# A change to a kernel

A Trainium2 kernel in raw Bass. Each change is traced through the code before it is run; then its result is given, and at the end why.

## The inputs

From the reference program:

~~~python
kernel_name = 'mk_adaln_d2_jaxref_r4_4881b5'
~~~

The reference program's inputs, by name, type and shape:

~~~text
L0_attn_query: float32 [4, 1024, 256]
L0_attn_Wq: float32 [256, 256]
L0_attn_bq: float32 [256]
L0_attn_Wk: float32 [256, 256]
L0_attn_bk: float32 [256]
L0_attn_Wv: float32 [256, 256]
L0_attn_bv: float32 [256]
L0_attn_Wo: float32 [256, 256]
L0_attn_bo: float32 [256]
L0_attn_conv_w: float32 [16, 16, 3]
L0_attn_conv_b: float32 [16]
L0_ffn_W_fc: float32 [1024, 256]
L0_ffn_W_proj: float32 [256, 1024]
L0_c: float32 [4, 256]
L0_wmod: float32 [256, 1536]
L1_attn_Wq: float32 [256, 256]
L1_attn_bq: float32 [256]
L1_attn_Wk: float32 [256, 256]
L1_attn_bk: float32 [256]
L1_attn_Wv: float32 [256, 256]
L1_attn_bv: float32 [256]
L1_attn_Wu: float32 [256, 256]
L1_attn_bu: float32 [256]
L1_attn_Wo: float32 [256, 256]
L1_attn_bo: float32 [256]
L1_attn_scale: float32 [256]
L1_ffn_Wg: float32 [256, 8]
L1_ffn_W1: float32 [8, 256, 512]
L1_ffn_W2: float32 [8, 256, 512]
L1_ffn_W3: float32 [8, 512, 256]
L1_c: float32 [4, 256]
L1_wmod: float32 [256, 1536]
~~~

## The kernel

This version passes the check below. Parts that the changes do not touch are left out, as marked.

~~~python
from contextlib import ExitStack
import numpy as np
import concourse.bass as bass
from concourse import mybir
ALU = mybir.AluOpType
ACT = mybir.ActivationFunctionType
AX = mybir.AxisListType.X
F32 = mybir.dt.float32
F32R = mybir.dt.float32r
F16 = mybir.dt.float16
BF16 = mybir.dt.bfloat16
U32 = mybir.dt.uint32
I32 = mybir.dt.int32
P = 128
# ... lines 15 to 33 left out
def adaln_two_layer_kernel(nc, query, Wq0, bq0, Wk0, bk0, Wv0, bv0, Wo0, bo0, conv_w, conv_b, W_fc, W_proj, c0, wmod0,
                           Wq1, bq1, Wk1, bk1, Wv1, bv1, Wu1, bu1, Wo1, bo1, scale1, Wg, W1, W2, W3, c1, wmod1, out):
    B, S, E = query.shape
    H0, _, KS = conv_w.shape
# ... lines 38 to 40 left out
    NX, _, HID = W1.shape
    T = S // P
    C = E // P
    FC = F // P
    HC = HID // P
    G = 2
    TG = T // G
# ... lines 48 to 57 left out
    NG = B * G
    GT = TG * P
    LAYERS = 2
    STEPS, BETA, THRESHOLD = 5, np.float32(0.9), np.float32(1.0)
    TOP = 2
    TINY = 1e-30
    BLK = 2 * P
    REGION = B * S + BLK
    NBK = (TOP * B * S + NX * (BLK - 1)) // BLK
# ... lines 67 to 76 stand in the diff
        def sb(name, shape, dt=F32):
            return ctx.enter_context(nc.sbuf_tensor(name, shape, dt))
        def sem(name):
            return ctx.enter_context(nc.semaphore(name))
# ... lines 81 to 83 left out
        rank_bonus = sb("rank_bonus", [P, NX])
# ... lines 85 to 106 left out
        X = sb("X", [P, T, E])
        MOD = sb("MOD", [P, 2, 6, E])
# ... lines 109 to 118 left out
        KV = [sb(f"KV{i}", [P, C, P]) for i in range(2)]
# ... lines 120 to 127 left out
        top = sb("top", [P, 8, T])
        before = sb("before", [P, P], BF16)
        every = sb("every", [P, P], BF16)
# ... lines 131 to 137 stand in the diff
        KB = 256
# ... lines 139 to 145 stand in the diff
            if len(shape) == 1:
                return flat
            if len(shape) == 2:
                return flat.rearrange("p (a b) -> p a b", b=shape[1])
            if len(shape) == 3:
                return flat.rearrange("p (a b c) -> p a b c", b=shape[1], c=shape[2])
            raise ValueError(shape)
        MODA = MOD[:, :, :, :].rearrange("p l m e -> p (l m) e")[:, 0:2 * (B + 1), :].rearrange(
# ... lines 154 to 180 left out
        Q_hi = at(0, C, S, space=split)
        Q_lo = at(8, C, S, space=split)
        Kt_hi = [at(16 + 8 * i, C, S, space=split) for i in range(2)]
        Kt_lo = [at(32 + 8 * i, C, S, space=split) for i in range(2)]
        Kt = [Hn[:, :, :].rearrange("p (c a) e -> p c (a e)", c=C), hT[:, :, :]]
        hid = at(0, FC, GT)
        T1 = at(16, TG, 4 * E)
        EX = at(32, TG, 2 * E)
        gained = at(32, TG, E)
# ... lines 190 to 202 stand in the diff
        spare = hT[:, :, :].rearrange("p c n -> p (c n)")
        qT = [spare[:, i * E:(i + 1) * E].rearrange("p (c n) -> p c n", c=C) for i in range(3)]
        kT = [spare[:, (3 + i) * E:(4 + i) * E].rearrange("p (c n) -> p c n", c=C) for i in range(3)]
        prod = spare[:, 6 * E:8 * E].rearrange("p (k e) -> p k e", k=2)
# ... lines 207 to 218 stand in the diff
        W3_lo = [at(36 + 8 * s, HC, E, space=split) for s in range(2)]
        x_hi = [at(48 + 2 * s, C, BLK, space=split) for s in range(2)]
# ... lines 221 to 241 stand in the diff
        pv_banks = [ctx.enter_context(nc.psum_tensor(f"pv_bank{i}", [P, 512], F32)) for i in range(2)]
        bank = [score_c[:, 0:512], score_c[:, 512:1024], pv_banks[0][:, :], pv_banks[1][:, :]]
# ... lines 244 to 247 left out
        first_ps = [bank[0], bank[1], wide[0], wide[1]]
        qkv_ps = [bank[0], bank[1]] + wide
        pv_tiles = [b.rearrange("p (k n) -> p k n", n=64)[:, 0:2, 0:VW] for b in bank[2:4]]
# ... lines 251 to 339 left out
        s_blank = sem("s_blank")
# ... lines 341 to 352 left out
        s_w3_hi = sem("s_w3_hi")
        s_w3_lo = sem("s_w3_lo")
# ... lines 355 to 359 left out
        s_gatedx = sem("s_gatedx")
        s_g_hi = sem("s_g_hi")
# ... lines 362 to 370 stand in the diff
        square_weights = [(Wq0, WqT0, None), (Wk0, WkT0, None), (Wv0, WvT0, None), (Wo0, WoT0, None),
                          (Wq1, WqkvuT1, 0), (Wk1, WqkvuT1, 1), (Wv1, WqkvuT1, 2), (Wu1, WqkvuT1, 3),
                          (Wo1, WoT1, None)]
        wt_banks = []
        for i, (_, dst, slot) in enumerate(square_weights):
            blocks = [stage_sq[i][:, oc, ic * P:(ic + 1) * P] for ic in range(C) for oc in range(C)]
            wt_banks.append((blocks, dst[:, :, :] if slot is None else dst[:, :, slot * E:(slot + 1) * E]))
        for ic in range(C):
            for half in range(2):
                blocks = [stage_fc[:, 4 * half + k, ic * P:(ic + 1) * P] for k in range(4)]
                wt_banks.append((blocks, WfcT[:, ic:ic + 1, half * 512:(half + 1) * 512]))
        for pair in range(FC // 2):
# ... lines 383 to 394 left out
        def _(sp):
# ... lines 396 to 411 left out
            def load_batch(b, g):
                tiles = slice(g * TG, (g + 1) * TG)
                sp.dma_start(X[:, tiles, :], x_dram[b, :, tiles, :]).then_inc(s_x, 16)
            def load_mod(b):
                for l in range(2):
                    sp.dma_start(MODV[b % 2][:, l, :, :], mod_rows_dram[l, b, :].rearrange(
                        "(m e) -> m e", e=E).partition_broadcast(P)).then_inc(s_md[b % 2], 16)
            def transpose_probs(t):
                r = t % RINGP
                sp.wait_ge(s_p_lo, t + 1)
                if t >= RINGP:
# ... lines 423 to 429 stand in the diff
                    load_batch((b + 1) % B, g)
                for t in range(b * TILES, (b + 1) * TILES):
# ... lines 432 to 434 left out
            def load_heads(n):
                sp.dma_start(AL[n % 2], group_rows(a_dram, n)).then_inc(s_al[n % 2], 16)
            def load_rows(n):
                sp.dma_start(XB[n % 4], group_rows(x_dram, n)).then_inc(s_xb[n % 4], 16)
            def middle(n):
# ... lines 440 to 443 left out
                if 0 <= done < NG:
                    sp.wait_ge(s_h[3], done + 1)
                    sp.dma_start(group_rows(res_dram, done), XB[done % 4]).then_inc(s_xres, 16)
# ... lines 447 to 451 left out
            def block_weights(k, s, wait):
                e = sp.value_load(table[0:1, 0, bass.ds(k, 1)], min_val=0, max_val=NX - 1)
                if wait:
# ... lines 455 to 458 left out
                return e
            def block_rows(k, s, wait):
# ... lines 461 to 481 stand in the diff
                sp.dma_start(mod_rows_dram[l], mod_rows[:, l, :]).then_inc(s_modst, 16)
            sp.wait_ge(s_modst, 32)
# ... lines 484 to 498 left out
            sp.wait_ge(s_afree, 16 * (B + 1))
            for n in range(-1, NG + 1):
# ... lines 501 to 532 stand in the diff
            nc.gpsimd.affine_select(out=causal[:, :], in_=causal[:, :], compare_op=ALU.is_ge, fill=0.0, base=0,
# ... lines 534 to 539 stand in the diff
            nc.gpsimd.tensor_tensor(before[:, :], causal[:, :], ident[:, :], ALU.subtract)
# ... lines 541 to 555 left out
            def tick(m):
                return nc.gpsimd.tensor_tensor(pool_tick[:, m:m + 1], ident[:, 0:1], ident[:, 0:1], ALU.mult)
# ... lines 558 to 573 left out
            def split_keys(b, h, i):
                for c in range(C):
                    pool.wait_ge(s_kt_hi, b * (H0 * C) + h * C + c + 1)
                    nc.gpsimd.tensor_tensor(Kt_lo[i][:, c, :], Kt[i][:, c, :], Kt_hi[i][:, c, :].bitcast(F32),
                                            ALU.subtract).then_inc(s_kt_lo, 1)
            def split_v(b, h, i):
# ... lines 580 to 586 left out
                nc.gpsimd.tensor_tensor(part[2], V_rest, part[1], ALU.subtract).then_inc(s_vhead, 1)
# ... lines 588 to 607 left out
            tick(3).then_inc(s_zero, 1)
            for n in range(NG + 2):
                if n < NG:
                    for j in range(TG):
                        pool.wait_ge(s_p1sb, n * 2 * TG + 2 * j + 2)
                        nc.gpsimd.tensor_tensor(T1[:, j, :], T1[:, j, :], bqkvu_row[:, :], ALU.add).then_inc(s_t1, 1)
                    nc.gpsimd.drain()
# ... lines 615 to 662 stand in the diff
            pe.wait_ge(s_ident, 1)
# ... lines 664 to 723 left out
            def score_tile(b, h, hs, qt):
                i, lt = hs % 2, hs * T + qt
                if qt == 0:
                    pe.wait_ge(s_kt_lo, b * (H0 * C) + h * C + C)
# ... lines 728 to 737 left out
            def times_v(b, h, hs, qt):
                i, lt, r = hs % 2, hs * T + qt, qt % RINGP
                t = b * TILES + h * T + qt
                if qt == 0:
                    pe.wait_ge(s_vhead, b * H0 + h + 1)
# ... lines 743 to 785 left out
            def heads_out(n):
                pe.wait_ge(s_al[n % 2], 16 * (n // 2 + 1))
                if n >= 2:
                    pe.wait_ge(s_at[1], (n - 1) * TG)
                    pe.wait_ge(s_kv, kv_count((n - 1) * TG - 1 - n % G))
# ... lines 791 to 817 left out
            def project1(n):
                pe.wait_ge(s_hT[2], n * C + C)
                for u in range(2 * TG):
                    j, half = u // 2, u % 2
# ... lines 822 to 866 left out
            def linear_c(n, j):
                t = n * TG + j
                o = bank[t % 2][:, 0:E]
                first = t % T == 0
# ... lines 871 to 910 left out
            def ranks(b):
                pe.wait_ge(s_onehot, b + 1)
                pe.wait_ge(s_spk, min(2 * (b * G + 4), 2 * NG))
# ... lines 914 to 972 left out
            def block_output(k, s, hc, reused):
                if hc == 0:
                    pe.wait_ge(s_w3_lo, k + 1)
                    if reused:
                        pe.wait_ge(s_yo, k - 1)
# ... lines 978 to 984 left out
            def expert_block(k, s, seen, old, last_block):
                block_features(k, s, 2, old > 0)
                if not last_block:
                    block_rows(k + 1, 1 - s, seen, True)
                block_output(k, s, 0, old > 1)
                block_features(k, s, 3, old > 0)
                block_output(k, s, 1, old > 1)
                for i in range(2):
                    if not last_block:
                        block_features(k + 1, 1 - s, i, True)
                    block_output(k, s, 2 + i, old > 1)
# ... lines 996 to 1030 left out
        def _(act):
# ... lines 1032 to 1040 left out
            copy(silu_wide[:, :, :], siluT[:, 0, :, 0:1].to_broadcast([P, C, P])).then_inc(s_silu_wide, 1)
            act.wait_ge(s_first_ps, 1)
            copy(MODA[:, 0, 0, :], wide[0][:, 0:E]).then_inc(s_first_shift, 1)
            def keep_weights(banks):
                for i in banks:
                    out_w = wt_banks[i][1]
                    act.wait_ge(s_wt_ps, i + 1)
                    copy(out_w, bank[i % 4][:, :].rearrange("p (a b) -> p a b", a=out_w.shape[1])).then_inc(s_wt_sb, 1)
            def roots(n, k):
# ... lines 1050 to 1052 left out
                nc.scalar.activation(std[:, 0:TG], ln_var[:, 0:TG], ACT.Exp, scale=-0.5).then_inc(s_std[k], 1)
            def features(n, k, dst):
                for c in range(C):
                    act.wait_ge(s_hT_ps[k], n * C + c + 1)
                    copy(dst[:, c, :], bank[c][:, :]).then_inc(s_hT[k], 1)
            def first_roots(seen):
# ... lines 1059 to 1061 left out
                nc.scalar.activation(std[:, :], ln_var[:, :], ACT.Exp, scale=-0.5).then_inc(s_std0, 1)
# ... lines 1063 to 1070 left out
            def first_tap(h, i, c):
                nc.scalar.activation(Kt[i][:, c, :], K_raw[:, c, 0:S], ACT.Copy,
                                     scale=filt[:, c, bass.ds(h, 1), 0]).then_inc(s_ktap, 1)
            def middle_tap(h):
                nc.scalar.activation(tap_mid, K_raw[:, 0, 1:1 + S], ACT.Copy,
                                     scale=filt[:, 0, bass.ds(h, 1), 1]).then_inc(s_mid, 1)
            def exponentials(b, h, hs, qt):
# ... lines 1078 to 1084 left out
                nc.scalar.activation(P_hi[r], ps, ACT.Copy, scale=PSCALE).then_inc(s_p_hi, 1)
            def attention_head(b, h, hs):
                ahead, i = hs + 2 < H0, hs % 2
# ... lines 1088 to 1107 left out
            def project_out(n, layer):
                for j in range(TG):
# ... lines 1110 to 1112 left out
                    copy(AT[layer][j % 2].rearrange("p a b -> p (a b)"), bank[j % 2][:, 0:E]).then_inc(s_at[layer], 1)
# ... lines 1114 to 1128 left out
            def project1(n):
                for u in range(2 * TG):
                    j, half = u // 2, u % 2
# ... lines 1132 to 1135 left out
                    copy(T1[:, j, half * 512:(half + 1) * 512], bank[u % 2][:, :]).then_inc(s_p1sb, 1)
# ... lines 1137 to 1140 left out
            def elu_exps(n, j):
# ... lines 1142 to 1144 left out
                nc.scalar.activation(EX[:, j, :], EX[:, j, :], ACT.Exp, scale=-1.0).then_inc(s_eluexp, 1)
# ... lines 1146 to 1160 left out
            def linear(n):
# ... lines 1162 to 1172 left out
                nc.scalar.activation(std[:, 0:TG], ln_var[:, 0:TG], ACT.Exp, scale=-0.5).then_inc(s_rms, 1)
            def logits(n):
                features(n, 3, hT3)
                act.wait_ge(s_logit, n + 1)
                copy(gate[0][:, n % G * TG:(n % G + 1) * TG, :],
                     bank[2][:, 0:TG * NX].rearrange("p (t x) -> p t x", x=NX)).then_inc(s_logit_sb, 1)
            def middle(n):
# ... lines 1180 to 1206 left out
                if n >= 2 and n % 2 == 1:
                    act.wait_ge(s_gap, (n - 2) // G + 1)
                    nc.scalar.activation(top[:, 3, :], top[:, 2, :], ACT.Exp).then_inc(s_gexp, 1)
            def rows_hi(k, s):
                act.wait_ge(s_xt, k + 1)
                copy(x_hi[s].rearrange("p c n -> p (c n)"), bank[0][:, :]).then_inc(s_x_hi, 1)
# ... lines 1213 to 1215 left out
            def out_weights_hi(s, seen):
                act.wait_ge(s_w3[s], seen)
                copy(W3_hi[s], W3s[s]).then_inc(s_w3_hi, 1)
            def hidden(k, hc, between, reused):
                n = HC * k + hc
                act.wait_ge(s_hx, n + 1)
                nc.scalar.activation(silu[hc % 2], wide[hc][:, 0:BLK], ACT.Silu).then_inc(s_silux, 1)
# ... lines 1223 to 1226 left out
                copy(G_hi[hc], wide[hc][:, 0:BLK]).then_inc(s_g_hi, 1)
            def nothing():
                return None
            def expert_block(k, s, half_k, old, ahead):
                hidden(k, 2, (lambda: rows_hi(k + 1, 1 - s)) if ahead > 0 else nothing, old > 0)
                hidden(k, 3, (lambda: out_weights_hi(1 - s, half_k * 16 + 16 * (1 + s))) if ahead > 0 else nothing,
                       old > 0)
                if ahead > 0:
                    for i in range(2):
                        hidden(k + 1, i, (lambda: weights_hi(s, i, half_k * 32 + 64)) if ahead > 1 else nothing, True)
            def experts():
# ... lines 1238 to 1243 left out
                for k in range(2):
                    expert_block(k, k, 0, k, 2)
                with act.Fori(1, (NBK - 3) // 2) as pair:
                    for s in range(2):
# ... lines 1248 to 1259 stand in the diff
                for n in range(3):
                    act.wait_ge(s_modps, 3 * l + n + 1)
# ... lines 1262 to 1264 left out
            for g in range(G):
                first_features(0, g)
            with act.Fori(0, B) as b:
# ... lines 1268 to 1290 left out
                with act.Fori(0, 2) as part:
                    for k in range(SPAN):
                        attention_head(b, part * SPAN + (2 + k), 2 + k)
                for h in range(H0 - 2, H0):
                    attention_head(b, h, h)
# ... lines 1296 to 1303 stand in the diff
            for k in range(NBK):
                V_.memset(count[:, k:k + 1], float(k))
            for x in range(NX):
                V_.memset(region[:, x:x + 1], float(x * REGION))
                V_.memset(free_row[:, x:x + 1], float(x * REGION))
            V_.memset(blockdiag[:, :], 0.0)
            for x in range(NX):
                V_.memset(rank_bonus[:, x:x + 1], float(NX - x))
# ... lines 1312 to 1314 left out
            def row(b, l, m, n):
# ... lines 1316 to 1324 left out
            def norm(n, k, dst):
# ... lines 1326 to 1336 left out
                if k == 3 and n >= 4:
                    dve.wait_ge(s_scat, TOP * T * 16 * (n // G - 1))
# ... lines 1339 to 1389 left out
            def largest(b, h, hs, qt):
# ... lines 1391 to 1394 left out
                V_.tensor_scalar(exp_bias[:, i:i + 1], neg_max[:, i:i + 1], convb_row[:, bass.ds(h, 1)],
                                 convb_row[:, bass.ds(h, 1)], ALU.subtract, ALU.add).then_inc(s_max, 1)
            def probs_lo(b, h, hs, qt):
# ... lines 1398 to 1401 left out
                V_.scalar_tensor_tensor(out=P_lo[r], in0=scores[lt % 3][:, :], scalar=PSCALE, in1=P_hi[r],
                                        op0=ALU.mult, op1=ALU.subtract).then_inc(s_p_lo, 1)
            def sums(b, h, qt, whole):
# ... lines 1405 to 1408 left out
                V_.reciprocal(row_inv[:, qt:qt + 2, bass.ds(h, 1)], pv[:, :, 0:1]).then_inc(s_sums, 1)
# ... lines 1410 to 1454 left out
            def project_out(n, layer, dsts, bias):
                for i in range(2):
                    part = XB[n % 4][:, 2 * i:2 * i + 2, :]
                    dve.wait_ge(s_op[layer], n * TG + 2 * i + 2)
                    V_.tensor_tensor(prod, dsts[i].rearrange("p (k e) -> p k e", k=2),
                                     bias[:, :].unsqueeze(1).to_broadcast([P, 2, E]),
                                     ALU.add).then_inc(s_op_used[layer], 1)
# ... lines 1462 to 1466 left out
            def heads_out(n):
                dve.wait_ge(s_xb[n % 4], 16 * (n // 4 + 1))
                dve.wait_ge(s_md[n // G % 2], 32 * (n // G // 2 + 1))
# ... lines 1470 to 1474 left out
            def spikes(n):
                for i in range(2):
# ... lines 1477 to 1486 left out
                    pair = slice(2 * i, 2 * i + 2)
# ... lines 1488 to 1496 left out
            def activate1(n):
# ... lines 1498 to 1501 left out
                for j in range(TG):
                    V_.scalar_tensor_tensor(out=T1[:, j, 0:2 * E], in0=T1[:, j, 0:2 * E], scalar=0.0, in1=EX[:, j, :],
                                            op0=ALU.max, op1=ALU.add).then_inc(s_elu, 1)
                V_.drain()
            def spread(n, j):
# ... lines 1507 to 1512 left out
                for h in range(4):
                    r = slice(32 * h, 32 * h + 32)
                    last = V_.tensor_copy(qexps[t % 2][r, :, h, :], wide[t % 2][r, 0:E].rearrange("p (c n) -> p c n", c=C))
                last.then_inc(s_qexp, 1)
            def sum_key_values(n, j):
                t = n * TG + j
# ... lines 1519 to 1526 stand in the diff
                diag = blockdiag[:, :].unsqueeze(1).to_broadcast([P, C, P])
                if t % T >= 1:
                    V_.tensor_tensor(kv_new[:, :, :], ps, diag, ALU.mult)
                    V_.drain()
                    V_.tensor_tensor(KV[(t + 1) % 2][:, :, :], KV[t % 2][:, :, :], kv_new[:, :, :],
                                     ALU.add).then_inc(s_kv, 1)
                else:
                    V_.tensor_tensor(KV[(t + 1) % 2][:, :, :], ps, diag, ALU.mult).then_inc(s_kv, 1)
                V_.drain()
            def mask(n, j):
                t = n * TG + j
                for c in range(C):
# ... lines 1539 to 1541 left out
                    V_.tensor_tensor(EM[:, c, :, :], bank[2 + c][:, :].rearrange("p (h n) -> p h n", h=4),
                                     causal[:, :].unsqueeze(1).to_broadcast([P, 4, P]), ALU.mult).then_inc(s_em, 1)
# ... lines 1544 to 1567 left out
            def choose(b):
# ... lines 1569 to 1571 left out
                def first_largest(src, one, m):
                    V_.tensor_reduce(top[:, m, :], src, AX, ALU.max)
                    V_.drain()
                    V_.tensor_tensor(eq, src, wide_(m), ALU.is_equal)
# ... lines 1576 to 1578 left out
                    V_.tensor_reduce(top[:, 4, :], eq, AX, ALU.max)
                    V_.drain()
                    V_.tensor_tensor(one, eq, wide_(4), ALU.is_equal)
# ... lines 1582 to 1587 stand in the diff
                V_.tensor_scalar(cmb, one1, -3.0e38, None, ALU.mult)
                V_.drain()
                V_.tensor_tensor(L2, L2, cmb, ALU.add)
                V_.drain()
                first_largest(L2, one2, 1)
                V_.tensor_tensor(top[:, 2, :], top[:, 1, :], top[:, 0, :], ALU.subtract).then_inc(s_gap, 1)
                V_.tensor_tensor(chosen[:, :, :], one1, one2, ALU.add).then_inc(s_onehot, 1)
            def find_places(b):
# ... lines 1596 to 1604 stand in the diff
                V_.drain()
                V_.tensor_tensor(free_row[:, :], free_row[:, :], bank[3][:, T * NX:(T + 1) * NX], ALU.add)
# ... lines 1607 to 1609 left out
                for k, rows in enumerate((eq, cmb)):
                    V_.reduce_sum(place_all[:, b, k * T:(k + 1) * T], rows, AX)
                V_.drain()
                if b > 0:
                    dve.wait_ge(s_scat, TOP * T * 16 * b)
                V_.tensor_copy(place[:, :], place_all[:, b, :]).then_inc(s_place, 1)
# ... lines 1616 to 1632 left out
            def block_table():
# ... lines 1634 to 1656 left out
                V_.reduce_sum(first1, past_rows, AX)
                V_.tensor_scalar(table_f[:, 0, :], past1, float(NX - 1), None, ALU.min)
                V_.drain()
                V_.tensor_tensor(first1, count[:, :], first1, ALU.subtract)
                V_.tensor_scalar(past1, past1, float(REGION), None, ALU.mult)
                V_.drain()
                V_.scalar_tensor_tensor(out=table_f[:, 1, :], in0=first1, scalar=float(BLK), in1=past1,
# ... lines 1664 to 1682 stand in the diff
                                 x_hi[s].rearrange("p c n -> p (c n)").bitcast(F32), ALU.subtract).then_inc(s_x_lo, 1)
            def hidden(k, hc, between=None):
                n = HC * k + hc
                dve.wait_ge(s_silux, n + 1)
                V_.tensor_tensor(wide[hc][:, 0:BLK], wide[hc][:, BLK:2 * BLK], silu[hc % 2],
                                 ALU.mult).then_inc(s_gatedx, 1)
                if between is not None:
# ... lines 1690 to 1732 stand in the diff
            V_.tensor_scalar(filt[:, :, :, :], filt[:, :, :, :], isd, None, ALU.mult)
# ... lines 1734 to 1736 left out
            for m in (1, 4):
                V_.tensor_scalar(m6[:, :, m, :], m6[:, :, m, :], 1.0, None, ALU.add)
# ... lines 1739 to 1752 left out
            with dve.Fori(0, B) as b:
# ... lines 1754 to 1758 left out
                for c in range(C):
                    dve.wait_ge(s_q_hi, b * C + c + 1)
                    V_.tensor_tensor(Q_lo[:, c, :], QT[:, c, :], Q_hi[:, c, :].bitcast(F32),
                                     ALU.subtract).then_inc(s_q_lo, 1)
                for c in range(C):
                    dve.wait_ge(s_kt_hi, b * (H0 * C) + c + 1)
                    V_.tensor_tensor(Kt_lo[0][:, c, :], Kt[0][:, c, :], Kt_hi[0][:, c, :].bitcast(F32),
                                     ALU.subtract).then_inc(s_kt_lo, 1)
                dve.wait_ge(s_modst, 32)
                for u in range(8, 12):
                    j = 2 * (u - 8)
                    dve.wait_ge(s_qkv_ps, b * 12 + u + 1)
                    V_.tensor_tensor(V[:, j:j + 2, :], qkv_ps[u % 6].rearrange("p (k e) -> p k e", k=2),
                                     bv_row[:, :].unsqueeze(1).to_broadcast([P, 2, E]), ALU.add).then_inc(s_v, 1)
# ... lines 1773 to 1777 left out
                with dve.Fori(0, 2) as part:
                    for k in range(SPAN):
                        attention_head(b, part * SPAN + (2 + k), 2 + k)
                for h in range(H0 - 2, H0):
# ... lines 1782 to 1784 left out
                middle(n)
# ... lines 1786 to 1793 stand in the diff
        'L1_attn_bu', 'L1_attn_Wo', 'L1_attn_bo', 'L1_attn_scale', 'L1_ffn_Wg', 'L1_ffn_W1', 'L1_ffn_W2',
# ... lines 1795 to 1814 left out
~~~

## The check

Each version is built for the chip and then run in the instruction-level simulator with its race detector on. The run must end, and the outputs must be finite and agree with the reference within bounds. A version can fail by a data race, a semaphore race, a deadlock, NaN or inf, wrong values, a read of memory that it has not written, or a refusal by the build. The simulator fills memory that was never written with NaN and refuses most reads of bytes that still belong to an earlier tile.

## Change 1, to the kernel above

~~~diff
--- before.py
+++ after.py
@@ -67,10 +67,13 @@
     TRASH = NX * REGION
     ROWS = TRASH + (NBK - TOP * B * S // BLK + 1) * BLK
     BLANKS = ROWS // P
-    assert ROWS % P == 0 and BLANKS <= B * H0 * S // P
+    RW = E + 4
+    SUMS = B * S + P
+    CLEARED = SUMS // P
+    assert ROWS % P == 0 and BLANKS + CLEARED <= B * H0 * S // P
     mod_rows_dram = nc.dram_tensor("mod_rows_scratch", (2, B, NMOD), F32, kind="Internal").ap()
-    routed_dram = nc.dram_tensor("routed_rows_scratch", (ROWS, E), F32, kind="Internal").ap()
-    expert_dram = nc.dram_tensor("expert_rows_scratch", (NBK * BLK, E), F32, kind="Internal").ap()
+    routed_dram = nc.dram_tensor("routed_rows_scratch", (ROWS, RW), F32, kind="Internal").ap()
+    sums_dram = nc.dram_tensor("expert_sums_scratch", (SUMS, E), F32, kind="Internal").ap()
     heads_dram = nc.dram_tensor("heads_scratch", (B, S, E), F32, kind="Internal").ap()
     resid_dram = nc.dram_tensor("residual_scratch", (B, S, E), F32, kind="Internal").ap()
     with ExitStack() as ctx:
@@ -131,7 +134,12 @@
         chosen = sb("chosen", [P, T, NX], BF16)
         place = sb("place", [P, TOP * T], U32)
         place_all = sb("place_all", [P, B, TOP * T])
-        weight_all = sb("weight_all", [P, B, TOP * T])
+        weights = sb("weights", [P, TOP * T])
+        blank = sb("blank", [P, RW])
+        own_row = sb("own_row", [P, T])
+        to_row = sb("to_row", [P, 2, 2], U32)
+        to_weight = sb("to_weight", [P, 2, 2])
+        is_first = sb("is_first", [P, 2])
         region = sb("region", [P, NX])
         free_row = sb("free_row", [P, NX])
         count = sb("count", [P, NBK])
@@ -139,7 +147,7 @@
         work = sb("work", [P, 52 * KB + 16])
         with nc.sbuf_tensor("split", [P, 64 * KB], F32R) as split:
             pass
-        arena = sb("arena", [P, 64 * KB])
+        arena = sb("arena", [P, 64 * KB + 64])
         def at(kib, *shape, space=work):
             n = int(np.prod(shape))
             flat = space[:, int(kib * KB):int(kib * KB) + n]
@@ -190,13 +198,14 @@
         cnt = at(36, TG * E // 2).bitcast(BF16).rearrange("p (t e) -> p t e", e=E)
         qexps = [at(40 + 4 * i, C, 4, P) for i in range(2)]
         O1 = at(48, TG, E)
-        XB = [at(k, TG, E, space=arena) for k in (56, 60, 0, 4)]
+        XB = [at(k, TG, E, space=arena) for k in (56.25, 60.25, 0, 4)]
         EM = at(8, C, 4, P, space=arena)
         NB = at(12, TG, E, space=arena)
-        H3 = [at(16 + 4 * i, TG, E, space=arena) for i in range(4)]
-        hT3 = at(32, C, GT, space=arena)
-        MODV = [MOD[:, :, :, :], at(36, 2 * 6, E, space=arena).rearrange("p (l m) e -> p l m e", l=2)]
-        AL = [at(48 + 4 * i, TG, E, space=arena) for i in range(2)]
+        routed = [at(16 + TG * RW / KB * i, TG, RW, space=arena) for i in range(4)]
+        H3 = [r[:, :, 0:E] for r in routed]
+        hT3 = at(32.25, C, GT, space=arena)
+        MODV = [MOD[:, :, :, :], at(36.25, 2 * 6, E, space=arena).rearrange("p (l m) e -> p l m e", l=2)]
+        AL = [at(48.25 + 4 * i, TG, E, space=arena) for i in range(2)]
         hTa = Hn[:, 0:TG, :].rearrange("p (c a) e -> p c (a e)", c=C)
         AT = [[Hn[:, TG + 2 * layer + i, :].rearrange("p (c n) -> p c n", c=C) for i in range(2)]
               for layer in range(LAYERS)]
@@ -207,12 +216,11 @@
         spare2 = X[:, :, :].rearrange("p t e -> p (t e)")
         gate = [spare2[:, i * T * NX:(i + 1) * T * NX].rearrange("p (t x) -> p t x", x=NX) for i in range(6)]
         relu = [spare2[:, 1024 + i * GT:1024 + (i + 1) * GT] for i in range(2)]
-        blank = KV[0][:, :, :].rearrange("p c n -> p (c n)")
         W12s = [at(8 * s, 2 * C, HID) for s in range(2)]
         W3s = [at(16 + 4 * s, HC, E) for s in range(2)]
-        xrow = [at(24 + 2 * s, 2, E) for s in range(2)]
-        yrow = [at(28 + 2 * s, 2, E) for s in range(2)]
-        silu = [at(32 + i, BLK) for i in range(2)]
+        xrow = [at(24 + 2.125 * s, 2, RW) for s in range(2)]
+        yrow = [at(28.5 + 2 * s, 2, E) for s in range(2)]
+        silu = [at(36 + i, BLK) for i in range(2)]
         W12_hi = [at(16 * s, 2 * C, HID, space=split) for s in range(2)]
         W12_lo = [at(16 * s + 8, 2 * C, HID, space=split) for s in range(2)]
         W3_hi = [at(32 + 8 * s, HC, E, space=split) for s in range(2)]
@@ -221,21 +229,16 @@
         x_lo = [at(52 + 2 * s, C, BLK, space=split) for s in range(2)]
         G_hi = [at(56 + i, BLK, space=split) for i in range(HC)]
         G_lo = [at(60 + i, BLK, space=split) for i in range(HC)]
-        blocks_of = at(34, NX, NX)
-        nblk = at(34.5, NX)
-        upto = at(34.75, NX)
-        past = at(35, NBK, NX)
-        past_rows = at(36.5, NBK, NX)
+        blocks_of = at(33, NX, NX)
+        nblk = at(33.5, NX)
+        upto = at(33.75, NX)
+        past = at(34, NBK, NX)
+        past_rows = at(36, NBK, NX)
         table_f = at(38, 2, NBK)
         table = at(38.5, 2, NBK).bitcast(I32)
-        place_u = at(39, B * TOP * T).bitcast(U32)
         past1 = at(40, NBK)
         first1 = at(40.25, NBK)
-        spots2 = at(40.5, B * TOP * T)
-        shift = at(41, NX - 1, B * TOP * T)
-        RING = 8
-        Yg = at(0, RING * TOP, E)
-        weighed = [at(16 + i, E) for i in range(2)]
+        YB = [at(8 * b, T, E) for b in range(B)]
         XF = [Hn[:, :, :], hT[:, :, :].rearrange("p c (a e) -> p (c a) e", e=E), at(44, T, E), X[:, :, :]]
         gb_rows = MOD[:, 0, 0:B, :]
         score_c = ctx.enter_context(nc.psum_tensor("score_c", [P, 1024], F32))
@@ -362,9 +365,9 @@
         s_g = sem("s_g")
         s_o = sem("s_o")
         s_yo = sem("s_yo")
-        s_ys = [sem(f"s_ys{s}") for s in range(2)]
-        s_yg = [sem(f"s_yg{i}") for i in range(RING)]
-        s_half = sem("s_half")
+        s_meta = sem("s_meta")
+        s_added = sem("s_added")
+        s_sums_in = [sem(f"s_sums_in{b}") for b in range(B)]
         s_fin = sem("s_fin")
         NLOAD = 6 + 2 + 1
         NTABLE = 2 + 8 + 1 + H0
@@ -423,7 +426,10 @@
                     sp.wait_ge(s_pv, t - RINGP + 1)
                 sp.dma_start_transpose(PT_both[r], P_both[r]).then_inc(s_pt[r], 16)
                 if t < BLANKS:
-                    sp.dma_start(routed_dram[t * P:(t + 1) * P, :], blank).then_inc(s_blank, 16)
+                    sp.dma_start(routed_dram[t * P:(t + 1) * P, :], blank[:, :]).then_inc(s_blank, 16)
+                elif t < BLANKS + CLEARED:
+                    r = (t - BLANKS) * P
+                    sp.dma_start(sums_dram[r:r + P, :], blank[:, 0:E]).then_inc(s_blank, 16)
             def attention_batch(b):
                 sp.wait_ge(s_hT0_ps, (b + 1) * G * C)
                 for g in range(G):
@@ -461,21 +467,16 @@
                 row = sp.value_load(table[0:1, 1, bass.ds(k, 1)], min_val=0, max_val=ROWS - BLK)
                 if wait:
                     sp.wait_ge(s_xt, k - 1)
+                    sp.wait_ge(s_meta, k - 1)
                 sp.dma_start(xrow[s], routed_dram[bass.ds(row, BLK), :].rearrange("(t p) e -> p t e", p=P)
                              ).then_inc(s_xr[s], 16)
             def block_out_weights(k, s, e, wait):
                 if wait:
                     sp.wait_ge(s_w3_lo, k - 1)
                 sp.dma_start(W3s[s], W3[e].rearrange("(c p) n -> p c n", p=P)).then_inc(s_w3[s], 16)
-            def store_block(k, s):
-                sp.wait_ge(s_yo, k + 1)
-                sp.dma_start(expert_dram[bass.ds(k * BLK, BLK), :].rearrange("(t p) e -> p t e", p=P),
-                             yrow[s]).then_inc(s_ys[s], 16)
-            def fetch_block(k, s, wait, store):
+            def fetch_block(k, s, wait):
                 e = block_weights(k, s, wait)
                 block_rows(k, s, wait)
-                if store:
-                    store_block(k - 4, s)
                 block_out_weights(k, s, e, wait)
             sp.wait_ge(s_modrow, 1)
             for l in range(2):
@@ -501,32 +502,34 @@
                 middle(n)
             sp.wait_ge(s_scat, B * TOP * T * 16)
             sp.wait_ge(s_table1, 1)
-            fetch_block(0, 0, False, False)
-            fetch_block(1, 1, False, False)
+            fetch_block(0, 0, False)
+            fetch_block(1, 1, False)
             for b in range(B):
                 sp.dma_start(XF[b], res_dram[b]).then_inc(s_fin_in, 16)
             for b in range(B):
                 sp.dma_start(gb_rows[:, b, :],
                              mod_rows_dram[1, b, 5 * E:6 * E].partition_broadcast(P)).then_inc(s_fin_in, 16)
-            fetch_block(2, 0, True, False)
-            fetch_block(3, 1, True, False)
+            fetch_block(2, 0, True)
+            fetch_block(3, 1, True)
             with sp.Fori(2, (NBK - 1) // 2) as pair:
                 for s in range(2):
-                    fetch_block(pair * 2 + s, s, True, True)
-            fetch_block(NBK - 1, 0, True, True)
-            for k in range(NBK - 4, NBK):
-                store_block(k, k % 2)
+                    fetch_block(pair * 2 + s, s, True)
+            fetch_block(NBK - 1, 0, True)
+            sp.wait_ge(s_added, 32 * NBK)
+            for b in range(B):
+                sp.dma_start(YB[b], sums_dram[b * S:(b + 1) * S, :].rearrange("(t p) e -> p t e", p=P)
+                             ).then_inc(s_sums_in[b], 16)
             for b in range(B):
                 for g in range(G):
                     tiles = slice(g * TG, (g + 1) * TG)
-                    sp.wait_ge(s_fin, b * T + (g + 1) * TG)
+                    sp.wait_ge(s_fin, b * G + g + 1)
                     sp.dma_start(out_dram[b, :, tiles, :], XF[b][:, tiles, :]).then_inc(s_out, 16)
             sp.wait_ge(s_out, B * G * 16)
         @block.gpsimd
         def _(pool):
             nc.gpsimd.memset(ident[:, :], 0.0)
             nc.gpsimd.memset(causal[:, :], 1.0)
-            nc.gpsimd.memset(blank, 0.0)
+            nc.gpsimd.memset(blank[:, :], 0.0)
             nc.gpsimd.drain()
             nc.gpsimd.affine_select(out=ident[:, :], in_=ident[:, :], compare_op=ALU.not_equal, fill=1.0, base=0,
                                     pattern=[[-1, P]], channel_multiplier=1)
@@ -534,6 +537,11 @@
                                     pattern=[[1, P]], channel_multiplier=-1)
             nc.gpsimd.drain()
             nc.gpsimd.memset(tiny[:, :], TINY)
+            nc.gpsimd.iota(own_row[:, :], pattern=[[P, T]], base=0, channel_multiplier=1,
+                           allow_small_or_imprecise_dtypes=True)
+            nc.gpsimd.drain()
+            nc.gpsimd.tensor_scalar(blank[:, E:E + 1], own_row[:, 0:1], float(B * S), None, ALU.add)
+            nc.gpsimd.drain()
             nc.gpsimd.memset(eps_ln[:, :], 1e-5).then_inc(s_ident, 1)
             nc.gpsimd.memset(pool_tick[:, :], 0.0)
             nc.gpsimd.memset(every[:, :], 1.0)
@@ -615,48 +623,44 @@
                 if n >= 2 and n % 2 == 1:
                     b = (n - 2) // G
                     if b == 0:
-                        pool.wait_ge(s_blank, 16 * BLANKS)
+                        pool.wait_ge(s_blank, 16 * (BLANKS + CLEARED))
                     pool.wait_ge(s_place, b + 1)
                     for k in range(TOP):
                         for j in range(T):
                             u = k * T + j
                             nc.gpsimd.indirect_dma_start(routed_dram[:, :],
                                                          bass.IndirectOffsetOnAxis(place[:, u:u + 1], 0),
-                                                         H3[(b * G + j // TG) % 4][:, j % TG, :], None
+                                                         routed[(b * G + j // TG) % 4][:, j % TG, :], None
                                                          ).then_inc(s_scat, 16)
             def weights_lo(k, s, i):
                 pool.wait_ge(s_w12_hi, 2 * k + i + 1)
                 part = slice(C * i, C * i + C)
                 nc.gpsimd.tensor_tensor(W12_lo[s][:, part, :], W12s[s][:, part, :], W12_hi[s][:, part, :].bitcast(F32),
                                         ALU.subtract).then_inc(s_w12_lo, 1)
-            def out_weights_lo(k, s):
-                pool.wait_ge(s_w3_hi, k + 1)
-                nc.gpsimd.tensor_tensor(W3_lo[s], W3s[s], W3_hi[s].bitcast(F32), ALU.subtract).then_inc(s_w3_lo, 1)
-            def block_split(k, s):
-                out_weights_lo(k + 1, 1 - s)
+            def add_block(k, s):
+                pool.wait_ge(s_yo, k + 1)
+                for t in range(2):
+                    nc.gpsimd.indirect_dma_start(sums_dram[:, :], bass.IndirectOffsetOnAxis(to_row[:, s, t:t + 1], 0),
+                                                 yrow[s][:, t, :], None, compute_op=ALU.add).then_inc(s_added, 16)
+            def block_split(k, s, first):
                 weights_lo(k + 2, s, 0)
+                if not first:
+                    if first is None:
+                        pool.wait_ge(s_added, 32 * k - 32)
+                    add_block(k - 1, 1 - s)
                 weights_lo(k + 2, s, 1)
             for s in range(2):
                 for i in range(2):
                     weights_lo(s, s, i)
-                if s == 0:
-                    out_weights_lo(0, 0)
-            with pool.Fori(0, (NBK - 3) // 2) as pair:
+            block_split(0, 0, True)
+            block_split(1, 1, False)
+            with pool.Fori(1, (NBK - 3) // 2) as pair:
                 for s in range(2):
-                    block_split(pair * 2 + s, s)
-            block_split(NBK - 3, 0)
-            out_weights_lo(NBK - 1, 0)
-            for s in range(2):
-                pool.wait_ge(s_ys[s], 16 * ((NBK + 1 - s) // 2))
-            for n in range(B * T):
-                if n >= RING:
-                    pool.wait_ge(s_fin, n - RING + 1)
-                for k in range(TOP):
-                    at_k = (n // T * TOP + k) * T + n % T
-                    nc.gpsimd.indirect_dma_start(Yg[:, TOP * (n % RING) + k, :], None, expert_dram[:, :],
-                                                 bass.IndirectOffsetOnAxis(
-                                                     place_u[:, at_k:at_k + 1], 0)
-                                                 ).then_inc(s_yg[n % RING], 16)
+                    block_split(pair * 2 + s, s, None)
+            block_split(NBK - 3, 0, None)
+            for k in range(NBK - 3, NBK):
+                pool.wait_ge(s_added, 32 * k)
+                add_block(k, k % 2)
         @block.tensor
         def _(pe):
             mm = nc.tensor.matmul
@@ -1248,12 +1252,6 @@
                         expert_block(pair * 2 + s, s, pair, 2, 2)
                 for k in range(NBK - 3, NBK):
                     expert_block(k, k % 2, k // 2, 2, NBK - 1 - k)
-            def weigh_first(n):
-                act.wait_ge(s_yg[n % RING], 16 * TOP * (n // RING + 1))
-                if n >= 2:
-                    act.wait_ge(s_fin, n - 1)
-                nc.scalar.activation(weighed[n % 2], Yg[:, TOP * (n % RING), :], ACT.Copy,
-                                     scale=weight_all[:, n // T, n % T:n % T + 1]).then_inc(s_half, 1)
             keep_weights(range(3))
             first_roots(1)
             for l in range(2):
@@ -1296,8 +1294,6 @@
             for n in range(-1, NG + 2):
                 middle(n)
             experts()
-            for n in range(B * T):
-                weigh_first(n)
         @block.vector
         def _(dve):
             V_ = nc.vector
@@ -1519,8 +1515,6 @@
                 if t % T == T - 1:
                     return
                 dve.wait_ge(s_kvps, kv_count(t))
-                if t == 1:
-                    dve.wait_ge(s_blank, 16 * BLANKS)
                 if t >= 1:
                     dve.wait_ge(s_o1, t)
                 ps = wide[2 + t % 2][:, 0:E].rearrange("p (c n) -> p c n", c=C)
@@ -1582,6 +1576,10 @@
                     V_.drain()
                 dve.wait_ge(s_logit_sb, G * (b + 1))
                 first_largest(L, one1, 0)
+                for g in range(G):
+                    meta, tiles = routed[(b * G + g) % 4], slice(g * TG, (g + 1) * TG)
+                    V_.tensor_scalar(meta[:, :, E + 3:E + 4], top[:, 4, tiles].unsqueeze(2), -1.0, float(NX), ALU.mult, ALU.add)
+                    V_.tensor_scalar(meta[:, :, E:E + 1], own_row[:, tiles].unsqueeze(2), float(b * S), None, ALU.add)
                 V_.tensor_scalar(L2, one1, -1.0, 1.0, ALU.mult, ALU.add)
                 V_.drain()
                 V_.tensor_tensor(L2, L2, L, ALU.mult)
@@ -1596,9 +1594,15 @@
                 dve.wait_ge(s_gexp, b + 1)
                 V_.tensor_scalar(top[:, 5, :], top[:, 3, :], 1.0, None, ALU.add)
                 V_.drain()
-                V_.reciprocal(weight_all[:, b, 0:T], top[:, 5, :])
-                V_.drain()
-                V_.tensor_tensor(weight_all[:, b, T:2 * T], top[:, 3, :], weight_all[:, b, 0:T], ALU.mult)
+                V_.reciprocal(weights[:, 0:T], top[:, 5, :])
+                V_.drain()
+                V_.tensor_tensor(weights[:, T:2 * T], top[:, 3, :], weights[:, 0:T], ALU.mult)
+                V_.drain()
+                for g in range(G):
+                    meta, tiles = routed[(b * G + g) % 4], slice(g * TG, (g + 1) * TG)
+                    second = weights[:, T + g * TG:T + (g + 1) * TG].unsqueeze(2)
+                    V_.tensor_scalar(meta[:, :, E + 1:E + 2], second, 1.0, None, ALU.mult)
+                    V_.tensor_tensor(meta[:, :, E + 2:E + 3], weights[:, tiles].unsqueeze(2), second, ALU.subtract)
                 dve.wait_ge(s_rank, b + 1)
                 V_.tensor_tensor(L2, bank[3][:, 0:T * NX].rearrange("p (t x) -> p t x", x=NX),
                                  free_row[:, :].unsqueeze(1).to_broadcast([P, T, NX]), ALU.add)
@@ -1664,19 +1668,6 @@
                                         op0=ALU.mult, op1=ALU.add)
                 V_.drain()
                 V_.tensor_copy(table, table_f).then_inc(s_table1, 1)
-                spots = place_all[:, :, :].rearrange("p b k -> p (b k)")
-                V_.tensor_scalar(upto, nblk, float(BLK), float(-REGION), ALU.mult, ALU.add)
-                V_.drain()
-                for x in range(1, NX):
-                    V_.tensor_scalar(shift[:, x - 1, :], spots, float(x * REGION), upto[:, x - 1:x],
-                                     ALU.is_ge, ALU.mult)
-                V_.drain()
-                V_.reduce_sum(spots2, shift.rearrange("p x k -> p k x"), AX)
-                V_.drain()
-                V_.tensor_tensor(spots2, spots2, spots, ALU.add)
-                V_.drain()
-                V_.tensor_copy(place_u, spots2)
-                V_.drain()
             def rows_lo(k, s):
                 dve.wait_ge(s_x_hi, k + 1)
                 V_.tensor_tensor(x_lo[s].rearrange("p c n -> p (c n)"), bank[0][:, :],
@@ -1690,43 +1681,58 @@
                     between()
                 dve.wait_ge(s_g_hi, n + 1)
                 V_.tensor_tensor(G_lo[hc], wide[hc][:, 0:BLK], G_hi[hc].bitcast(F32), ALU.subtract).then_inc(s_g, 1)
-            def keep_rows(k, s, stored):
+            def row_targets(k, s, added):
+                if added:
+                    dve.wait_ge(s_added, 32 * k - 32)
+                row = [xrow[s][:, :, E + i:E + i + 1].rearrange("p t i -> p (t i)") for i in range(4)]
+                V_.tensor_copy(to_row[:, s, :], row[0])
+                V_.tensor_scalar(is_first[:, :], row[3], table_f[:, 0, bass.ds(k, 1)], None, ALU.is_equal)
+                V_.drain()
+                V_.tensor_tensor(is_first[:, :], is_first[:, :], row[2], ALU.mult)
+                V_.drain()
+                V_.tensor_tensor(to_weight[:, s, :], is_first[:, :], row[1], ALU.add).then_inc(s_meta, 1)
+                V_.drain()
+            def out_weights_lo(k, s):
+                dve.wait_ge(s_w3_hi, k + 1)
+                V_.tensor_tensor(W3_lo[s], W3s[s], W3_hi[s].bitcast(F32), ALU.subtract).then_inc(s_w3_lo, 1)
+            def keep_rows(k, s, reused):
                 dve.wait_ge(s_o, HC * k + HC)
-                if stored is not None:
-                    dve.wait_ge(s_ys[s], stored)
-                V_.tensor_copy(yrow[s].rearrange("p t e -> p (t e)"), bank[2 + s][:, :]).then_inc(s_yo, 1)
-            def expert_block(k, s, half_k, old, ahead):
+                if reused:
+                    dve.wait_ge(s_added, 32 * k - 32)
+                for t in range(2):
+                    last = V_.tensor_scalar(yrow[s][:, t, :], bank[2 + s][:, t * E:(t + 1) * E],
+                                            to_weight[:, s, t:t + 1], None, ALU.mult)
+                last.then_inc(s_yo, 1)
+            def expert_block(k, s, old, ahead):
                 hidden(k, 2, (lambda: rows_lo(k + 1, 1 - s)) if ahead else None)
                 if old > 0:
-                    keep_rows(k - 1, 1 - s, None if old < 3 else half_k * 16 + 16 * (s - 1))
+                    keep_rows(k - 1, 1 - s, old >= 3)
                 hidden(k, 3)
                 if ahead:
+                    out_weights_lo(k + 1, 1 - s)
                     for i in range(2):
                         hidden(k + 1, i)
+                    row_targets(k + 1, 1 - s, old > 0)
             def experts():
                 rows_lo(0, 0)
+                out_weights_lo(0, 0)
                 for i in range(2):
                     hidden(0, i)
-                for k in range(2):
-                    expert_block(k, k, 0, k, True)
-                expert_block(2, 0, 1, 2, True)
-                expert_block(3, 1, 1, 3, True)
+                row_targets(0, 0, False)
+                for k in range(4):
+                    expert_block(k, k % 2, k, True)
                 with dve.Fori(2, (NBK - 3) // 2) as pair:
                     for s in range(2):
-                        expert_block(pair * 2 + s, s, pair, 3, True)
+                        expert_block(pair * 2 + s, s, 3, True)
                 for k in range(NBK - 3, NBK):
-                    expert_block(k, k % 2, k // 2, 3, k < NBK - 1)
-                keep_rows(NBK - 1, 0, 16 * ((NBK - 1) // 2))
-            def combine(n):
-                b, j = n // T, n % T
-                y = Yg[:, TOP * (n % RING) + 1, :]
-                dve.wait_ge(s_half, n + 1)
-                V_.scalar_tensor_tensor(out=y, in0=y, scalar=weight_all[:, b, T + j:T + j + 1], in1=weighed[n % 2],
-                                        op0=ALU.mult, op1=ALU.add)
-                V_.drain()
-                V_.tensor_tensor(y, y, gb_rows[:, b, :], ALU.mult)
-                V_.drain()
-                V_.tensor_tensor(XF[b][:, j, :], XF[b][:, j, :], y, ALU.add).then_inc(s_fin, 1)
+                    expert_block(k, k % 2, 3, k < NBK - 1)
+                keep_rows(NBK - 1, 0, True)
+            def combine(b, g):
+                half = slice(g * TG, (g + 1) * TG)
+                y = YB[b][:, half, :]
+                V_.tensor_tensor(y, y, gb_rows[:, b:b + 1, :].to_broadcast([P, TG, E]), ALU.mult)
+                V_.drain()
+                V_.tensor_tensor(XF[b][:, half, :], XF[b][:, half, :], y, ALU.add).then_inc(s_fin, 1)
             first_norm()
             dve.wait_ge(s_table, 16 * NTABLE)
             isd = float(1.0 / np.sqrt(D0))
@@ -1786,8 +1792,10 @@
             block_table()
             experts()
             dve.wait_ge(s_fin_in, 16 * (2 * B))
-            for n in range(B * T):
-                combine(n)
+            for b in range(B):
+                dve.wait_ge(s_sums_in[b], 16)
+                for g in range(G):
+                    combine(b, g)
 _INS = ['L0_attn_query', 'L0_attn_Wq', 'L0_attn_bq', 'L0_attn_Wk', 'L0_attn_bk', 'L0_attn_Wv', 'L0_attn_bv',
         'L0_attn_Wo', 'L0_attn_bo', 'L0_attn_conv_w', 'L0_attn_conv_b', 'L0_ffn_W_fc', 'L0_ffn_W_proj', 'L0_c',
         'L0_wmod', 'L1_attn_Wq', 'L1_attn_bq', 'L1_attn_Wk', 'L1_attn_bk', 'L1_attn_Wv', 'L1_attn_bv', 'L1_attn_Wu',
~~~

### Trace

1. The diff, in order.
   - Scratch: `routed_dram` rows grow to RW=E+4; `sums_dram` replaces `expert_dram`; an assert covers BLANKS+CLEARED.
   - SBUF: `weights`, `blank`, `own_row`, `to_row`, `to_weight`, `is_first` are new; `arena` gains 64 floats.
   - `routed`, H3, hT3, MODV, AL, XB, xrow, yrow, silu and the table temporaries move; YB replaces Yg.
   - Semaphores: `s_meta`, `s_added`, `s_sums_in` replace `s_ys`, `s_yg`, `s_half`.
   - SP clears sums, drops stores, loads YB. Pool fills `blank` and `own_row` and issues accumulating scatters.
   - ACT loses `weigh_first`. DVE loses the blank wait, writes metadata, takes `out_weights_lo`, and adds `row_targets`, a weighted `keep_rows` and a new `combine`.

2. Shapes. One 512-wide bank holds GT, so TG=4, T=8, S=1024; two E rows fill a bank, so E=256, C=2. Four XF entries and the 8 KiB YB spacing fit B=4. The old shift buffer fits NX=8. Then NBK=(8192+2040)//256=39, REGION=4352, ROWS=34816+2048=36864, BLANKS=288, CLEARED=33. The old assert needs 32*H0≥288; H0=16 gives 512≥321, and the new assert holds.

3. Arena in KiB. `routed` is 4.0625 per slot: 16, 20.0625, 24.125, 28.1875, ending at 32.25. hT3 ends at 36.25, MODV[1] at 48.25, AL at 56.25, XB[1] at 64.25, exactly 64*256+64 floats. Do the shifts meet expert-phase users of `split`? Weight fetches follow `sp.wait_ge(s_scat, B * TOP * T * 16)` and `s_table1`, so scatters have read `routed` and DVE is past MODV. The early load guards around `s_afree` are partly left out. Net SBUF growth is about 1.2 KiB; the total cannot be formed.

4. Work in KiB. xrow 24 to 26.03 and 26.125 to 28.16; yrow 28.5 to 32.5; blocks_of 33; nblk 33.5; upto 33.75; past 34 to 35.22; past_rows 36 to 37.22; silu 36 to 38; table_f 38 to 38.3; table 38.5 to 38.8. silu overlaps past_rows, but ACT writes it after blocks fetched behind `s_table1`. `row_targets` reads table_f late, and silu stops at 38. XF[2] starts at 44. No live overlap.

5. `blank`. Pool memsets it, drains, writes column E as p+4096, drains, then increments `s_ident`. SP reads it only after `s_p_lo`, reached through PE's `pe.wait_ge(s_ident, 1)`. The inner `r` is reassigned after the transpose used it. Sums are cleared by t=320, and pool waits 16*321 before the first scatter. The removed KV wait guarded the old blank in KV[0], which no DMA reads now; t=0 writes KV[1] without reading KV[0].

6. Metadata. `top[:, 4]` holds NX-x for the first expert, so column E+3 is x. It is read before the second `first_largest` and its drains. Columns E+1 and E+2 hold w2 and w1-w2, with a drain before `s_place`. Slot reuse at n=4 is covered by `dve.wait_ge(s_scat, TOP * T * 16 * (n // G - 1))`=256. The row weight is is_first*(w1-w2)+w2: w1 in the first expert's block, w2 otherwise. Blank rows have weight 0.

7. xrow lifetime. `row_targets` has no `s_xr` wait; `rows_lo` of that block came earlier on DVE and waited `s_x_hi`, behind `s_xt` and PE's read of the load. SP overwrites xrow[s] for block k after `s_xt` and `s_meta` ≥ k-1, so block k-2 is finished with it.

8. to_row, to_weight, yrow. `row_targets(2)` waits s_added 32 (block 0); `row_targets(20)` waits 608 (blocks 0 to 18); `row_targets(38)` waits 1184. `keep_rows(k)` from k=2 waits 32k-32, freeing yrow[s] from block k-2. `row_targets` ends in a drain, so to_weight is settled before use. The pointer scalar and one PSUM input are legal, and yrow is in SBUF.

9. Pool adds. k=0 adds nothing; k=1 adds block 0; k=2 waits 32 and adds block 1; the loop runs pair 1..17, k to 35; k=36 waits 1120 and adds 35; the tail waits 1152, 1184, 1216 and adds 36, 37, 38. Total 39*32=1248, SP's wait. Each wait equals everything issued before, so no partial count can satisfy it, and different experts adding one token are ordered.

10. Cycle? DVE at `row_targets(k+1)` needs add k-1. Pool first needs `weights_lo(k+2, s, 0)`, whose high half ACT writes inside `hidden(k+1, 0)`; DVE has done its part of that. SP's fetch of k+2 needs `s_meta` ≥ k+1 only after its weight load, and fetch k+1 needs `s_meta` ≥ k, met in block k-2. `keep_rows(k-1)` waits only for blocks to k-3. For block 0, DVE's `out_weights_lo` precedes `hidden(0, i)`; ACT's opening lines are left out, though the old pool order fits an early W3_hi. No cycle in printed lines.

11. W3_lo moved to DVE. Overwriting slot 1-s after `hidden(k, 3)` follows PE features that come after `block_output(k-1, ., 3)`, so the old reader is done.

12. Two adds of one block, t=0 and t=1, are in flight together. Can they share rows? Real tokens occur once per expert. Blank rows at partition p name row 4096+p in both halves, because region starts are multiples of 128. An all-blank block therefore accumulates twice into the same 128 rows with no wait between. The Trainium skill's DMA page says an accumulate holds nothing between its read and write, so an update may be lost. Here every addend is 0 and rows 4096 upward are never read back, so values survive. Whether the detector resolves indirect rows at that grain is not shown; this remains the main exposure. Within one DMA the indices are unique.

13. End. YB covers 0 to 32 after s_added 1248, which follows all reads of W12s, W3s, xrow and yrow. `own_row` is p+128j, matching `(t p)`. DVE waits `s_sums_in[b]`; `s_fin` reaches b*2+g+1 as SP expects. Every sums row was cleared.

14. Operand forms. The `p t i -> p (t i)` view merges a size-1 dim, harmless if accepted. Accumulation is issued from GpSimd, as that page requires. Hidden PE uses of the padded xrow and H3 cannot be checked.

15. Weighing: values, counts and lifetimes close. The riskiest access is the paired accumulate of step 12; real rows are closed by `pool.wait_ge(s_added, 32 * k - 32)` and one-token-per-expert blocks, while trash rows overlap harmlessly in value. A pass is expected, with a data race as the alternative.

Verdict before the run: it passes the check (chance of passing: 66 in 100).

### Result

The version failed with a data race.

~~~text
RaceCondition: Single-core race (core 0)
READ(expert_sums_scratch) without proper synchronization with prior op WRITE(expert_sums_scratch) that updates s_added to 144, but this READ only waited on s_added >= 128. Both are SDMA packets (numbered per (queue, engine) ring, over the whole run, in the order their producers registered them): prior is packet #99 on SWDGE queue 0 (qPoolDynamic) engine 0; current is packet #100 on SWDGE queue 0 (qPoolDynamic) engine 0: same ring (engine 0), but no packet from #99 up to (not including) #100 carries DMB, and a bit on the later packet itself orders nothing before it. Remedy: DMB on the earlier p [cut]
Prior Instruction I-2932 :  PL DMACopy out=[dt.float32@expert_sums_scratch_set:[[256, 4224], [1, 256]]] in=[dt.float32@work_set+7296:[[13328, 128], [1, 256]], dt.uint32@to_row_set:[[4, 128], [1, 1]], R[Pool_last_index_2930]] queue=qPoolDynamic mode=Copy oob_is_err=True cce_op=AluOpType.add single_packet=False ant_dge_precooked=False  update:S[s_added]+=16
Current Instruction I-2935 :  PL DMACopy out=[dt.float32@expert_sums_scratch_set:[[256, 4224], [1, 256]]] in=[dt.float32@work_set+7552:[[13328, 128], [1, 256]], dt.uint32@to_row_set+1:[[4, 128], [1, 1]], R[Pool_last_index_2933]] queue=qPoolDynamic mode=Copy oob_is_err=True cce_op=AluOpType.add single_packet=False ant_dge_precooked=False  update:S[s_added]+=16
~~~

## Trying a fix

Step 12 found this. In `add_block(4, 0)`, `t=0` raises `s_added` to 144, while `t=1` reads `expert_sums_scratch` knowing only 128, the count before the block. Shared blank rows need a wait between the halves; sharing a ring does not order them.

~~~diff
--- before.py
+++ after.py
@@ -641,4 +641,6 @@
                 pool.wait_ge(s_yo, k + 1)
                 for t in range(2):
+                    if t == 1:
+                        pool.wait_ge(s_added, 32 * k + 16)
                     nc.gpsimd.indirect_dma_start(sums_dram[:, :], bass.IndirectOffsetOnAxis(to_row[:, s, t:t + 1], 0),
                                                  yrow[s][:, t, :], None, compute_op=ALU.add).then_inc(s_added, 16)
~~~

Before the second half of block k, exactly 32k+16 has been issued, so the new wait requires the whole first accumulate; the existing waits separate blocks. Totals stay 1248, and no new storage is used. The wait depends only on a DMA already issued, so it adds no cycle. Remaining risks are a later fault in the final `YB` load or `combine`, or wrong values that the early stop hid. A pass is likely. Chance of passing: 86 in 100.

The patched version passed the check.

The run confirms that waiting between the two halves of a block removes the race, and that values and counts then agree with the reference; the patched version was not run on a chip. The patch cures the fault, since the second accumulate now starts after the first has landed. It gives up the overlap of the two adds in all 39 blocks, including those whose halves share no row.

## Why change 1 failed

The rule comes from the Trainium skill's DMA page: nothing holds an accumulate's bytes between its read and its write, so a second accumulate on them must wait for the first one's semaphore. Before the change, `store_block` wrote each block with plain stores to its own rows of `expert_dram`, so no two writes met.

On a chip (not run) an update of those trash rows could be lost, but each addend is 0 and SP loads only rows below B·S. The output would be unharmed by this pair.

The trace in hindsight. Step 12 found the exact pair, but step 15 let it close on value: "trash rows overlap harmlessly in value". The check fails on unordered accesses whatever they add, and its stated list counts a data race as a failure. Step 12 left open whether indirect rows are told apart. Either way the pair was exposed: whole-tensor tracking would flag any block, and row tracking would flag one with doubled blanks. Step 12 also spoke only of an all-blank block; fewer than 128 real rows in a block already leaves partitions blank in both halves.

Step 9's "Each wait equals everything issued before" holds for the waits between blocks. The `t=1` add follows one more issued DMA, worth 16, and the loop `for t in range(2)` of the failing version holds no `wait_ge`. Step 15 then cited `pool.wait_ge(s_added, 32 * k - 32)`, which orders earlier blocks and not the pair. With the alarm already raised in step 12, a data race deserved to be the forecast.

To carry over. When plain stores become accumulating scatters, check every two DMAs in flight for a shared destination row, padding rows included, and where they share one have the second ordered after the first, as here by a wait for the first one's full count; a zero addend or an unread row does not order them.
